# A change to a kernel

A Trainium2 kernel in raw Bass. Each change is traced through the code before it is run; then its result is given, and at the end why.

## The inputs

From the reference program:

~~~python
kernel_name = 'mk_hybrid_d1_jaxref_r8_df8f7e'
~~~

The reference program's inputs, by name, type and shape:

~~~text
L0_attn_a_hidden_state: float32 [4, 512, 128]
L0_attn_a_Wq: float32 [128, 32]
L0_attn_a_bq: float32 [32]
L0_attn_a_Wk: float32 [128, 32]
L0_attn_a_bk: float32 [32]
L0_attn_a_Wv: float32 [128, 32]
L0_attn_a_bv: float32 [32]
L0_attn_a_Wg: float32 [128, 32]
L0_attn_a_bg: float32 [32]
L0_attn_a_Wo: float32 [32, 128]
L0_attn_a_bo: float32 [128]
L0_attn_b_in_proj_w: float32 [128, 512]
L0_attn_b_conv_w: float32 [256, 4]
L0_attn_b_conv_b: float32 [256]
L0_attn_b_x_proj_w: float32 [256, 40]
L0_attn_b_dt_proj_w: float32 [8, 256]
L0_attn_b_dt_proj_b: float32 [256]
L0_attn_b_A_log: float32 [256, 16]
L0_attn_b_D_skip: float32 [256]
L0_attn_b_out_proj_w: float32 [256, 128]
L0_ffn_Wqkv: float32 [6, 128, 3072]
L0_ffn_q_scale: float32 [6, 64]
L0_ffn_k_scale: float32 [6, 64]
L0_ffn_Wo: float32 [6, 1024, 128]
L0_ffn_ln_g: float32 [6, 128]
L0_ffn_ln_b: float32 [6, 128]
L0_ffn_W1: float32 [6, 128, 682]
L0_ffn_b1: float32 [6, 682]
L0_ffn_W2: float32 [6, 341, 128]
L0_ffn_b2: float32 [6, 128]
~~~

## The kernel

This version passes the check below. Parts that the changes do not touch are left out, as marked.

~~~python
import numpy as np
import concourse.bass as bass
from concourse import mybir
from contextlib import ExitStack
F32 = mybir.dt.float32
F32R = mybir.dt.float32r
BF16 = mybir.dt.bfloat16
I32 = mybir.dt.int32
ALU = mybir.AluOpType
ACT = mybir.ActivationFunctionType
AX = mybir.AxisListType
P = 128
B, T, D = 4, 512, 128
EPS = 1e-5
DEPTH, HEADS, DH, WIN = 6, 16, 64, 32
INNER = HEADS * DH
# ... lines 17 to 20 left out
TILES = T // P
WPT = P // WIN
CH = 512
NCH = 3 * INNER // CH
HC = CH // DH
QKC = 2 * INNER // CH
WQ = 3 * INNER // 4
PHASE = DEPTH * B
# ... lines 29 to 32 left out
PAIRS = 16 * 16
# ... lines 34 to 36 left out
NST, DIN, RANK, CONV = 16, 256, 8, 4
BC = 2 * NST
SHIFT = 2 * (CONV - 1)
# ... lines 40 to 44 left out
def cnt(it, per_unit, j, k=0):
    return it * (TILES * per_unit) + (per_unit * j + k)
def wait(eng, sem, value):
    if isinstance(value, int) and value <= 0:
        return
    eng.wait_ge(sem, value)
def build(nc, a):
    ctx = ExitStack()
    with ctx:
        def sb(name, shape, dt=F32):
            return ctx.enter_context(nc.sbuf_tensor(name, shape, dt))
        def sem(name):
            return ctx.enter_context(nc.semaphore(name))
        xm = sb("x_main", [P, B, T])
        xpad = sb("x_ffn", [P, B, SHIFT + T])
        xf = xpad[:, :, SHIFT - 1:]
        ident = sb("ident", [P, P])
        center = sb("center", [P, P])
# ... lines 63 to 74 left out
        norm_sq = sb("norm_sq", [P, T])
        norm_cols = sb("norm_cols", [P, 3, TILES])
        psum = ctx.enter_context(nc.psum_tensor("psum", [P, 8, CH], F32))
# ... lines 78 to 83 left out
        zeroed = sem("zeroed")
        x_in = sem("x_in")
        x_tr = sem("x_tr")
        x_ready = sem("x_ready")
# ... lines 88 to 105 left out
        def fsb(name, shape, dt=F32):
            return fctx.enter_context(nc.sbuf_tensor(name, shape, dt))
# ... lines 108 to 113 left out
            m["sq"] = fsb("squares", [P, 2, CH])
# ... lines 115 to 124 left out
            m["kt"] = fsb("k_t", [P, HP, WIN + T])
# ... lines 126 to 145 left out
            gb["zero"] = fsb("gla_zero", [P, P])
# ... lines 147 to 149 left out
            gb["sq"] = fsb("gla_state_q", [P, RING, T])
# ... lines 151 to 155 left out
        def mamba_buffers():
            mb = {}
# ... lines 158 to 188 stand in the diff
        gs = {n: sem("g_" + n) for n in (
# ... lines 190 to 196 stand in the diff
            "xs_hi", "xs_lo", "wstaged", "whi_done", "wconv", "qkv_mm", "sq_done", "m_done", "red_done",
            "seed", "newton", "add_done", "rot_done", "v_ev", "vp0", "vp1", "vp2", "vp3", "pn_done", "oT_ev", "qkT_mm",
            "qkT_ev", "s_mm", "max_done", "sub_done", "den_sum", "exp1_done", "exp0_done", "den_done", "pT_mm", "pT_ev",
            "o_mm", "wo_in", "w1_in", "w2_in", "vec_in", "qks_in", "rots_done", "d1_mm", "d1_ev",
# ... lines 201 to 208 stand in the diff
                nc.tensor.wait_ge(S["xs_lo"], cnt(it, 1, u, 1))
                nc.tensor.wait_ge(S["wconv"], layer * B + B)
            if c < 2:
                wait(nc.tensor, S["v_ev"], cnt(it, 2, u, c - 1))
            else:
                wait(nc.tensor, S["sq_done"], cnt(it, QKC, u, c - 1))
                wait(nc.tensor, S["m_done"], cnt(it, QKC, u, c - 1))
            cols = slice(c * CH, (c + 1) * CH)
# ... lines 217 to 221 left out
        def pe_qk_t(it, u, after, groups):
            for g in groups:
                nc.tensor.wait_ge(S["rot_done"], cnt(it, QKC, u, g + 1))
# ... lines 225 to 246 left out
        def pe_scores(it, u, half):
# ... lines 248 to 255 left out
            for hp in range(4 * half, 4 * half + 4):
                for par in range(2):
                    rows = slice(64 * par, 64 * par + 64)
# ... lines 259 to 266 left out
        def pe_pv(it, u, half):
            for hp in range(4 * half, 4 * half + 4, 2):
                for w in range(WPT):
                    for j in range(2):
                        for par in range(2):
                            rows = slice(64 * par, 64 * par + 64)
# ... lines 273 to 296 left out
                nc.tensor.wait_ge(S["stream"], B + e + 1)
        def pe_wo(it, u, out=o_ps[0]):
# ... lines 299 to 344 left out
        def pe_tail_down(e):
            nc.tensor.wait_ge(S["hidden_done"], e + 1)
            for j, (_, n) in enumerate(DT_TILES):
                last = nc.tensor.matmul(tail_ps[1][0], m["w2"][:n, j, :], m["h"][:n, j, :], start=(j == 0), stop=(j == 2))
# ... lines 349 to 356 stand in the diff
                last = nc.tensor.matmul(out[:, t:t + 1], norm_sq[:, t * P:(t + 1) * P], mean[:, 0:1], start=True, stop=True)
            last.then_inc(N["var_mm"], 1)
        def pe_norm_spread(b, out):
            nc.tensor.wait_ge(N["diag"], b + 1)
            nc.tensor.matmul(out, mean[:, :], norm_sq[:, :], start=True, stop=True).then_inc(N["spread_mm"], 1)
        def pe_body(layer, j, mlp, ahead, norm=False):
            it = layer * B + j
            for u in range(TILES):
# ... lines 365 to 412 left out
                if ahead or u + 3 < TILES:
# ... lines 414 to 425 stand in the diff
                pe_body(layer, j, j > 0, True)
            for l in range(layer + 1, layer + DEPTH - 1):
                for j in range(B):
                    pe_body(l, j, True, True)
            for j in range(B):
                pe_body(layer + DEPTH - 1, j, True, j < B - 1, first == 0 and j == B - 1)
# ... lines 432 to 440 left out
        def act_square(it, u, c):
            nc.scalar.wait_ge(S["qkv_mm"], cnt(it, NCH, u, c + 1))
            wait(nc.scalar, S["red_done"], cnt(it, QKC, u, c - 1))
            nc.scalar.activation(m["sq"][:, c % 2, :], proj_ps[c % 2], ACT.Square).then_inc(S["sq_done"], 1)
        def act_v(it, u, c):
            nc.scalar.wait_ge(S["qkv_mm"], cnt(it, NCH, u, QKC + c + 1))
# ... lines 447 to 468 left out
        def act_probs_t(it, u):
            for g in range(2):
                nc.scalar.wait_ge(S["pT_mm"], cnt(it, 2, u, g + 1))
                wait(nc.scalar, S["o_mm"], cnt(it, 2, u - 1, 2))
                nc.scalar.activation(m["pt"][:, 4 * g:4 * g + 4, :], tr_ps[g].rearrange("p (i q) -> p i q", i=4),
                                     ACT.Copy).then_inc(S["pT_ev"], 1)
# ... lines 475 to 487 left out
        def act_center(e, src=o_ps[0]):
            nc.scalar.wait_ge(S["d2_mm"], e + 1)
            wait(nc.scalar, S["xn1"], e)
            nc.scalar.activation(ln_xc[:, :], src, ACT.Copy).then_inc(S["xc_ev"], 1)
            wait(nc.scalar, S["d5_mm"], e)
            nc.scalar.activation(ln_sq[:, :], src, ACT.Square).then_inc(S["xc_ev"], 1)
        def act_norm_square(b, src):
# ... lines 495 to 501 stand in the diff
            nc.scalar.activation(norm_cols[:, 0, :], src[:, 0:TILES], ACT.Identity, bias=eps_t[:, :]).then_inc(N["var"], 1)
            nc.scalar.activation(norm_cols[:, 1, :], src[:, 0:TILES], ACT.Ln, bias=eps_t[:, :]).then_inc(N["log"], 1)
            nc.scalar.wait_ge(N["log"], b + 1)
            nc.scalar.activation(norm_cols[:, 1, :], norm_cols[:, 1, :], ACT.Exp, scale=-0.5).then_inc(N["seed"], 1)
        def act_rstd(e, src=o_ps[1]):
            nc.scalar.wait_ge(S["d3_mm"], e + 1)
            wait(nc.scalar, S["hidden_done"], e)
            nc.scalar.activation(ln_rstd[:, :], src, ACT.Ln, bias=eps_t[:, :]).then_inc(S["logv_done"], 1)
            nc.scalar.wait_ge(S["logv_done"], e + 1)
            nc.scalar.activation(ln_rstd[:, :], ln_rstd[:, :], ACT.Exp, scale=-0.5).then_inc(S["rstd_done"], 1)
        def act_gelu(e, j, src=o_ps[1]):
# ... lines 513 to 520 left out
            nc.scalar.activation(m["gl"][:n, j % 2, :], src[:n, :], ACT.Gelu,
                                 bias=m["vec"][:n, 5 + j:6 + j]).then_inc(S["gelu_done"], 1)
# ... lines 523 to 528 stand in the diff
            k = it + B
            nc.scalar.wait_ge(S["wstaged"], (k + 1) * 16)
            nc.scalar.activation(m["wh"][:, (k // 4) % 2, bass.ds((k % 4) * WQ, WQ)], m["wst"][:, 0, :], ACT.Copy)\
                .then_inc(S["whi_done"], 1)
        def act_body(layer, j, mlp, ahead, more, norm=False):
            it = layer * B + j
            for u in range(TILES):
# ... lines 536 to 570 left out
                if norm and u == 2:
                    act_norm_seed(0, proj_ps[1])
                act_out_t(it, u)
                if ahead or u + 3 < TILES:
# ... lines 575 to 585 stand in the diff
                    act_xs(first, 2)
            act_qk_t(first, 0, range(4))
# ... lines 588 to 606 left out
        V = nc.vector
        def dve_tables(layer, half):
            V.wait_ge(S["qks_in"], (layer + 1) * 16)
            tiles = slice(2 * half, 2 * half + 2)
            wait(V, S["m_done"], (layer * B - 1) * (TILES * QKC) + (2 * half + 2) * QKC)
            V.tensor_tensor(m["rots"][:, tiles, :], m["rot"][:, tiles, :],
                            m["qks"][:, :].unsqueeze(1).to_broadcast([P, 2, 4 * DH]), ALU.mult)\
                .then_inc(S["rots_done"], 1)
        def dve_rotate(layer, j, u, chunks):
            it, t = layer * B + j, u % TILES
            if t % 2 == 0 and chunks[0] == 0:
                V.wait_ge(S["rots_done"], 2 * layer + (2 * ((j + u // TILES) // B) + t // 2 + 1))
            for c in chunks:
                o = 2 * DH * (c // 2)
                ps = proj_ps[c % 2].rearrange("p (h e) -> p h e", e=DH).unsqueeze(1).to_broadcast([P, 2, HC, DH])
                cos_sin = m["rots"][:, t, o:o + 2 * DH].rearrange("p (a e) -> p a e", a=2).unsqueeze(2)\
                    .to_broadcast([P, 2, HC, DH])
                V.wait_ge(S["sq_done"], cnt(it, QKC, u, c + 1))
                wait(V, S["add_done"], cnt(it, QKC, u, c - 1))
                V.tensor_tensor(m["mm"][:, c % 2, :, :].rearrange("p a (h e) -> p a h e", e=DH), ps, cos_sin, ALU.mult)\
                    .then_inc(S["m_done"], 1)
                V.tensor_reduce(m["ss"][:, HC * c:HC * c + HC],
                                m["sq"][:, c % 2, :].rearrange("p (h e) -> p h e", e=DH), AX.X, ALU.add)\
                    .then_inc(S["red_done"], 1)
# ... lines 631 to 666 left out
        def stream(b):
            return ((slice(0, 64), xf[0:64, b, 0:T]), (slice(64, 128), xf[64:128, b, 1:1 + T]))
        def dve_wo(it, u, src=o_ps[0]):
            b, at = (it + u // TILES) % B, u % TILES * P
            V.wait_ge(S["d1_mm"], cnt(it, 1, u, 1))
            low, high = xf[0:64, b, at:at + P], xf[64:128, b, 1 + at:1 + at + P]
            V.tensor_tensor(low, src[0:64, 0:P], low, ALU.add)
            V.tensor_tensor(high, src[64:128, 0:P], high, ALU.add).then_inc(S["d1_ev"], 1)
        def dve_norm(e):
# ... lines 676 to 681 left out
            V.tensor_scalar(m["xn"][:, :], m["xn"][:, :], m["vec"][:, 1:2], None, ALU.add).then_inc(S["xn2"], 1)
        def dve_hidden(e, j, src=o_ps[0]):
# ... lines 684 to 686 left out
            V.scalar_tensor_tensor(m["h"][:n, j, :], src[:n, :], m["vec"][:n, 2 + j:3 + j], m["gl"][:n, j % 2, :],
                                   ALU.add, ALU.mult).then_inc(S["hidden_done" if j == 2 else "h_done"], 1)
        def dve_down(e, src=o_ps[0]):
            V.wait_ge(S["d5_mm"], e + 1)
            V.wait_ge(S["d1_ev"], cnt(e, 1, TILES))
            for rows, x in stream(e % B):
                last_ = V.scalar_tensor_tensor(x, src[rows, :], m["vec"][rows, 8:9], x, ALU.add, ALU.add)
            last_.then_inc(S["stream"], 1)
        def dve_sum(b):
            V.wait_ge(S["stream"], PHASE + b + 1)
            for rows, x in stream(b):
                last = V.tensor_tensor(xm[rows, b, :], xm[rows, b, :], x, ALU.add)
            last.then_inc(x_ready, 1)
# ... lines 700 to 707 stand in the diff
                proj, nxt, prev = ahead or u + 2 < TILES, ahead or u + 1 < TILES, mlp or u > 0
                if proj:
                    dve_rotate(layer, j, u + 2, (0,))
# ... lines 711 to 743 left out
        def dve_weights(it):
# ... lines 745 to 747 left out
            hi = m["wh"][:, par, bass.ds(at, WQ)]
            V.tensor_scalar(hi, m["wst"][:, 0, :], 1.0, None, ALU.mult).then_inc(S["whi_done"], 1)
            V.wait_ge(S["whi_done"], k + 1)
            V.tensor_tensor(m["wl"][:, par, bass.ds(at, WQ)], m["wst"][:, 0, :], hi.bitcast(F32), ALU.subtract)\
# ... lines 752 to 763 stand in the diff
            for l in range(layer + 1, layer + DEPTH - 1):
                for j in range(B):
                    dve_body(l, j, True, True)
            for j in range(B):
                dve_body(layer + DEPTH - 1, j, True, j < B - 1, first == 0 and j == B - 1)
# ... lines 769 to 776 left out
        def pool_newton(it, u):
            n = [0]
            def link(ins):
                n[0] += 1
                ins.then_inc(S["newton"], 1)
                G.wait_ge(S["newton"], cnt(it, STEPS, u, n[0]))
            y, t_ = m["ny"][:, :], m["nt"][:, :]
            G.wait_ge(S["seed"], cnt(it, SEED, u, SEED))
            wait(G, S["rot_done"], cnt(it, QKC, u - 1))
# ... lines 786 to 794 left out
        def pool_xs(it, u):
            t, b = u % TILES, (it + u // TILES) % B
            G.wait_ge(S["xs_hi"], cnt(it, 1, u, 1))
            G.tensor_tensor(m["xl"][:, u % 2, :], xf[:, b, t * P:(t + 1) * P], m["xh"][:, u % 2, :].bitcast(F32),
                            ALU.subtract).then_inc(S["xs_lo"], 1)
# ... lines 800 to 825 left out
        def pool_norm(b):
            var, y, t_ = norm_cols[:, 0, :], norm_cols[:, 1, :], norm_cols[:, 2, :]
            G.wait_ge(N["var"], b + 1)
            G.wait_ge(N["seed"], b + 1)
            G.tensor_tensor(t_, y, y, ALU.mult).then_inc(N["newton"], 1)
            G.wait_ge(N["newton"], 4 * b + 1)
            G.tensor_tensor(t_, t_, var, ALU.mult).then_inc(N["newton"], 1)
            G.wait_ge(N["newton"], 4 * b + 2)
            G.tensor_scalar(t_, t_, -0.5 * P, 1.5 * P, ALU.mult, ALU.add).then_inc(N["newton"], 1)
            G.wait_ge(N["newton"], 4 * b + 3)
            G.tensor_tensor(y, y, t_, ALU.mult).then_inc(N["newton"], 1)
            G.wait_ge(N["newton"], 4 * b + 4)
            G.tensor_tensor(norm_sq[:, :].rearrange("p (t q) -> p t q", t=TILES),
                            ident[:, :].unsqueeze(1).to_broadcast([P, TILES, P]),
                            y.unsqueeze(2).to_broadcast([P, TILES, P]), ALU.mult).then_inc(N["diag"], 1)
        def pool_body(layer, j, ahead, more, norm=False):
            it = layer * B + j
            for u in range(TILES):
# ... lines 844 to 849 left out
                if norm and u == 3:
                    pool_norm(0)
                if u == 0 and more:
                    pool_weights(it)
# ... lines 854 to 863 stand in the diff
            for l in range(layer + 1, layer + DEPTH - 1):
                for j in range(B):
                    pool_body(l, j, True, True)
            for j in range(B):
                pool_body(layer + DEPTH - 1, j, j < B - 1, j < B - 1 or first == 0, first == 0 and j == B - 1)
        SP = nc.sync
        def sp_pairs(it, u):
            t = u % TILES
            SP.wait_ge(S["v_ev"], cnt(it, 2, u, 2))
            wait(SP, S["o_mm"], (it * TILES + (u - 2)) * 2)
            for par in range(2):
                for half in range(2):
                    for w in range(WPT):
# ... lines 877 to 880 left out
                        SP.dma_start(m["vp"][at:at + WIN, t, w, :],
                                     m["v"][WIN * src_w:WIN * src_w + WIN, slot, par, :])\
                            .then_inc(vp_sem[t], 16)
# ... lines 884 to 906 left out
        def sp_ffn(first):
# ... lines 908 to 931 left out
            for l in range(layer + 1, layer + DEPTH - 1):
                for j in range(B):
# ... lines 934 to 942 stand in the diff
            for b in range(B):
                nc.tensor.wait_ge(lnx_ev, 2 * (n + b + 1))
                for t in range(TILES):
                    last = nc.tensor.matmul(psum[:, B + b, t:t + 1], hidden[:, b % 3, t * P:(t + 1) * P], mean[:, 0:1],
                                            start=True, stop=True)
                last.then_inc(lnv_mm, 1)
            for b in range(B):
                nc.tensor.wait_ge(lnstd_done, n + b + 1)
                nc.tensor.wait_ge(ln_diag_done, n + b + 1)
# ... lines 952 to 958 stand in the diff
                    for rows, x in stream(b):
                        last = nc.scalar.activation(x, psum[rows, b, :], ACT.Copy)
                    last.then_inc(lnx_ev, 1)
                else:
                    nc.scalar.activation(xf[:, b, 1:1 + T], psum[:, b, :], ACT.Copy).then_inc(lnx_ev, 1)
                if b >= 3:
                    nc.scalar.wait_ge(lnv_mm, n + b - 2)
                nc.scalar.activation(hidden[:, b % 3, :], psum[:, b, :], ACT.Square).then_inc(lnx_ev, 1)
            for b in range(B):
                nc.scalar.wait_ge(lnv_mm, n + b + 1)
# ... lines 969 to 975 stand in the diff
                    for rows, x in stream(b):
                        last = V.tensor_tensor(x, x, psum[rows, B + b, :], ALU.mult)
                    last.then_inc(ln_done[stage], 1)
                else:
                    V.tensor_tensor(xf[:, b, 1:1 + T], xf[:, b, 1:1 + T], psum[:, B + b, :], ALU.mult)\
                        .then_inc(ln_done[stage], 1)
            for b in range(B):
                V.wait_ge(lnstd_done, n + b + 1)
                V.reciprocal(ln_cols[:, 1, b, :], ln_cols[:, 0, b, :]).then_inc(ln_rs, 1)
                if b >= 2:
                    scale(b - 2)
                V.wait_ge(ln_rs, n + b + 1)
                V.scalar_tensor_tensor(gelu[:, b % 2, :].rearrange("p (t q) -> p t q", t=TILES),
                                       ident[:, :].unsqueeze(1).to_broadcast([P, TILES, P]), float(P),
                                       ln_cols[:, 1, b, :].unsqueeze(2).to_broadcast([P, TILES, P]),
                                       ALU.mult, ALU.mult).then_inc(ln_diag_done, 1)
            scale(B - 2)
            scale(B - 1)
        def dve_add(stage):
            V.wait_ge(S["stream"], B + PHASE * stage)
# ... lines 996 to 1012 left out
            nc.tensor.wait_ge(gs["zero"], 1)
            nc.tensor.wait_ge(gs["proj_ev"], 4)
            nc.tensor.matmul(s_ps[0], gb["zero"][:, :], gb["v"][:, :], start=True, stop=False)
            def gather(v, r):
                nc.tensor.wait_ge(gs["sq"], v + 1)
# ... lines 1018 to 1036 left out
            nc.tensor.matmul(s_ps[0], gb["zero"][:, :], gb["v"][:, :], start=False, stop=True).then_inc(gs["sum_mm"], 1)
# ... lines 1038 to 1068 left out
        def dve_gla():
            V.memset(gb["zero"][:, :], 0.0).then_inc(gs["zero"], 1)
            V.wait_ge(gs["proj_ev"], 4)
            def one(v, r, first=False):
# ... lines 1073 to 1077 left out
                if not first:
                    V.wait_ge(gs["sq"], v - (RING - 1))
# ... lines 1080 to 1086 left out
            for b in range(B):
                V.wait_ge(gs["out_mm"], b + 1)
                V.scalar_tensor_tensor(xm[:, b, :], tr_ps[b % 2], gb["bo"][:, :], xm[:, b, :], ALU.add, ALU.add)\
                    .then_inc(x_ready, 1)
        def pool_gla():
            G.wait_ge(gs["proj_ev"], 4)
            def one(v, r, first=False):
# ... lines 1094 to 1096 left out
                G.tensor_tensor(gb["sq"][:, r, :], gb["st"][:, r, :], gb["q"][:, :], ALU.mult).then_inc(gs["sq"], 1)
            for r in range(RING):
                one(r, r, True)
            with nc.gpsimd.Fori(1, GK // RING) as i:
# ... lines 1101 to 1107 stand in the diff
        out_ps = front[1]
        bu_ps = [(mb_bu, mb_b[0]), (mb_bu, mb_b[1])]
        STEPS_M = B * NST
# ... lines 1111 to 1126 stand in the diff
                    T_.wait_ge(x_ready, 3 * B + b - 1)
            for k in taps:
                last = T_.matmul(front[j], mb["wt"][:, k, P * j:P * j + P], xpad[:, b, k:k + T],
                                 start=(k == 0), stop=(k == CONV - 1))
            if CONV - 1 in taps:
                last.then_inc(ms["conv_mm"], 1)
        def mb_gate(b, j):
            T_.wait_ge(ms["u_ev"], 2 * b + j + 1)
            T_.matmul(front[j], mb["win"][:, DIN + P * j:DIN + P * j + P], xf[:, b, 1:1 + T], start=True, stop=True)\
                .then_inc(ms["z_mm"], 1)
        def mb_x_proj(b):
            T_.wait_ge(ms["u_ev"], 2 * b + 2)
            T_.wait_ge(ms["z_ev"], 2 * b + 1)
            for j in range(2):
                last = T_.matmul(front[0], mb["xw"][:, j, :], mb["u"][:, j, :], start=(j == 0), stop=(j == 1))
            last.then_inc(ms["xd_mm"], 1)
        def mb_dt_proj(b, j):
            T_.wait_ge(ms["low"], b + 1)
            if j == 0:
                T_.wait_ge(ms["z_ev"], 2 * b + 2)
            else:
                T_.wait_ge(ms["rest"], b + 1)
            T_.matmul(dt_ps[j], mb["dtw"][:, P * j:P * j + P], mb["xdt"][:, :], start=True, stop=True)\
                .then_inc(ms["dt_mm"], 1)
        def mb_spread(s):
            b, n = divmod(s, NST)
            if n == 0:
                T_.wait_ge(ms["lo"], b + 1)
            if s >= 2:
                T_.wait_ge(ms["h"], 2 * s - 2)
            T_.matmul(mb_b[s % 2], mb["bc"][:, n, :], mb["parts"][:, b % 2, :], start=True, stop=True)\
                .then_inc(ms["b_mm"], 1)
            wait(T_, ms["c_ev"], s)
            T_.matmul(mb_c, mb["bc"][:, NST + n, :], mb["parts"][:, b % 2, :], start=True, stop=True)\
                .then_inc(ms["c_mm"], 1)
        def mb_skip(b):
            wait(T_, ms["yo"], 2 * b)
            for j in range(2):
                last = T_.matmul(mb_y[j], mb["skip"][:, j, :], mb["u"][:, j, :], start=True, stop=False)
            last.then_inc(ms["skip_mm"], 1)
        def mb_state_sum(s, j):
            T_.wait_ge(ms["hc"], 2 * s + j + 1)
            T_.matmul(mb_y[j], ident[:, :], mb["hc"][:, s % 2, j, :], start=False, stop=(s % NST == NST - 1))\
                .then_inc(ms["y_mm"], 1)
# ... lines 1171 to 1176 stand in the diff
        def pe_mamba():
            e = PHASE - 1
            pe_norm_center(1, proj_ps[0])
            mamba_in(T_)
            T_.wait_ge(ms["weights"], 3)
            T_.wait_ge(S["oT_ev"], cnt(PHASE, 2, 0) - 1)
            mb_conv(0, 0, (0, 1))
            T_.wait_ge(S["d1_ev"], cnt(PHASE, 1, 0) - 1)
# ... lines 1185 to 1189 left out
            T_.wait_ge(S["stream"], PHASE + B - 1)
# ... lines 1191 to 1204 left out
            pe_norm_spread(2, proj_ps[1])
            T_.wait_ge(N["centered"], 3)
            mb_spread(0)
            for s in range(STEPS_M):
                b, n = divmod(s, NST)
                if n == 1:
                    mb_skip(b)
# ... lines 1212 to 1224 stand in the diff
                        pe_norm_center(3, front[0])
                    if n == 1 and b == 0:
                        pe_norm_var(3, front[1])
                    if n == 2 and b == 0:
                        pe_norm_spread(3, front[1])
                    if n == (2 if b == 0 else 0):
                        if b == 0:
                            T_.wait_ge(N["centered"], B)
                        mb_conv(b + 1, 0, (0, 1))
                    if n == (3 if b == 0 else 2):
# ... lines 1235 to 1241 stand in the diff
                    if n == 6:
                        mb_gate(b + 1, 0)
                        mb_gate(b + 1, 1)
                        mb_x_proj(b + 1)
                    if n == 7:
                        mb_dt_proj(b + 1, 0)
# ... lines 1248 to 1254 stand in the diff
            wait(A_, ms["skip_mm"], b)
            wait(A_, ms["du"], 2 * b)
            for j in range(2):
                A_.activation(mb["u"][:, j, :], front[j], ACT.Silu, bias=mb["cols"][:, j, 0:1]).then_inc(ms["u_ev"], 1)
            wait(A_, ms["yo"], 2 * (b - 1))
            for j in range(2):
                A_.wait_ge(ms["z_mm"], 2 * b + j + 1)
                A_.activation(mb["zs"][:, b % 2, j, :], front[j], ACT.Silu).then_inc(ms["z_ev"], 1)
        def mb_first_part(b):
            A_.wait_ge(ms["xd_mm"], b + 1)
            wait(A_, ms["dt_mm"], 2 * b)
            A_.activation(mb["xdt"][:, :], front[0][0:RANK, :], ACT.Copy).then_inc(ms["low"], 1)
            wait(A_, ms["c_mm"], NST * (b - 1))
            A_.activation(mb["parts"][:, b % 2, :], front[0], ACT.Copy).then_inc(ms["hi"], 1)
        def mb_middle_part(b):
            A_.wait_ge(ms["rest"], b + 1)
            A_.activation(mb["parts"][64:P, b % 2, :], mb["rest"][64:P, :], ACT.Copy).then_inc(ms["mid"], 1)
# ... lines 1272 to 1302 left out
        def act_mamba():
# ... lines 1304 to 1309 left out
            A_.activation(mb["a"][:, :, :], mb["alog"][:, :, :], ACT.Exp).then_inc(ms["a1"], 1)
# ... lines 1311 to 1315 left out
            A_.wait_ge(ms["cols"], 2 + QUADS)
# ... lines 1317 to 1319 left out
            for i in range(QUADS):
                for j in range(2):
                    mb_quad(0, i, j)
                if i == 0:
                    act_norm_square(2, proj_ps[0])
                if i == 1:
                    act_norm_seed(2, proj_ps[1])
            for j in range(2):
                mb_relu_back(0, j)
# ... lines 1329 to 1334 stand in the diff
                    act_norm_seed(3, front[1])
                if b + 1 < B:
# ... lines 1337 to 1347 left out
                        mb_quad(b + 1, n - 10, 0)
                        mb_quad(b + 1, n - 10, 1)
# ... lines 1350 to 1355 stand in the diff
                V.memset(mb["quad"][:, i:i + 1], mid).then_inc(ms["cols"], 1)
            dve_wo(e, 3, s_ps[0])
            dve_norm(e)
            dve_norm_scale(1, proj_ps[1])
            mamba_in(V)
            V.tensor_scalar(mb["b2"][:, :], mb["cols"][:, :, 1], 2.0, None, ALU.mult).then_inc(ms["cols"], 1)
            V.wait_ge(ms["a1"], 1)
            V.tensor_scalar(mb["a"][:, :, :], mb["a"][:, :, :], -1.0, None, ALU.mult).then_inc(ms["cols"], 1)
            def rest_part(b):
                V.wait_ge(ms["hi"], b + 1)
                V.tensor_tensor(mb["rest"][64:P, :], front[0][64:P, :], mb["parts"][64:P, b % 2, :], ALU.subtract)\
                    .then_inc(ms["rest"], 1)
            def last_part(b):
                V.wait_ge(ms["mid"], b + 1)
                V.tensor_tensor(mb["parts"][96:P, b % 2, :], mb["rest"][96:P, :], mb["parts"][96:P, b % 2, :], ALU.subtract)\
                    .then_inc(ms["lo"], 1)
            def poly(b, i, j):
# ... lines 1373 to 1375 left out
                V.scalar_tensor_tensor(mb["pl"][:, j, :], dt_ps[j], LOG1P_QUADS[i][1], mb["pl" if i else "e"][:, j, :],
                                       ALU.add, ALU.mult).then_inc(ms["poly"], 1)
            def delta(b, j):
                V.wait_ge(ms["quad"], 2 * (QUADS + 1) * b + 2 * QUADS + j + 1)
                V.wait_ge(ms["poly"], 2 * QUADS * b + 2 * (QUADS - 1) + j + 1)
                wait(V, ms["da"], 2 * NST * (b - 1))
                V.scalar_tensor_tensor(mb["dl"][:, b % 2, j, :], mb["pl"][:, j, :], LOG1P_LEAD, dt_ps[j],
                                       ALU.mult, ALU.add).then_inc(ms["delta"], 1)
            def inputs(s):
                b, n = divmod(s, NST)
                V.wait_ge(ms["b_mm"], s + 1)
                for j in range(2):
# ... lines 1388 to 1391 left out
                    V.tensor_tensor(bu_ps[s % 2][j], mb_b[s % 2], mb["du"][:, b % 2, j, :], ALU.mult).then_inc(ms["bu"], 1)
            def scan(s):
                for j in range(2):
                    V.wait_ge(ms["bu"], 2 * s + j + 1)
                    V.wait_ge(ms["da"], 2 * s + j + 1)
# ... lines 1397 to 1411 stand in the diff
            dve_hidden(e, 2, tail_ps[2][0])
# ... lines 1413 to 1420 left out
            dve_norm_scale(2, proj_ps[1])
            for s in range(STEPS_M):
                b, n = divmod(s, NST)
                inputs(s)
                if b + 1 < B and n == 8:
                    rest_part(b + 1)
# ... lines 1427 to 1446 stand in the diff
                            mb["win"][:, 0:DIN].unsqueeze(1).to_broadcast([P, CONV, DIN]), ALU.mult)\
                .then_inc(ms["weights"], 1)
            for j in range(2):
                G.tensor_tensor(mb["skip"][:, j, :], ident[:, :], mb["cols"][:, j, 2:3].to_broadcast([P, P]), ALU.mult)\
                    .then_inc(ms["weights"], 1)
        def pool_mamba():
            def du(b, j):
                G.wait_ge(ms["delta"], 2 * b + j + 1)
                wait(G, ms["bu"], 2 * NST * (b - 1))
# ... lines 1456 to 1461 left out
            for s in range(STEPS_M):
                b, n = divmod(s, NST)
                G.wait_ge(ms["c_ev"], s + 1)
                for j in range(2):
                    G.wait_ge(ms["h"], 2 * s + j + 1)
# ... lines 1467 to 1472 stand in the diff
                    du(b + 1, 0)
# ... lines 1474 to 1477 left out
        xrows = m["qk"][:, :, :].rearrange("p u n -> p (u n)")[:, 0:2 * 1024].rearrange("p (n c) -> p n c", c=D)
        @block.sync
        def _(sp):
            sp.dma_start(xrows, xin).then_inc(x_in, 16)
            for dst, name in CONSTS:
                sp.dma_start(dst[:], a[name]).then_inc(consts, 16)
# ... lines 1484 to 1486 left out
            sp.wait_ge(x_ready, 2 * B)
            sp.dma_start(m["rot"][:], a["rot"]).then_inc(rot_in, 16)
# ... lines 1489 to 1491 left out
            sp.wait_ge(out_ev, 4)
            sp.dma_start(xout, xrows).then_inc(out_st, 16)
            sp.wait_ge(out_st, 16)
        @block.tensor
        def _(pe):
            pe.wait_ge(consts, 16 * len(CONSTS))
            pe.wait_ge(x_in, 16)
            for g in range(B):
                if g >= 2:
                    pe.wait_ge(x_ready, g - 1)
# ... lines 1502 to 1504 left out
            pe_ln(0)
            pe_gla()
# ... lines 1507 to 1513 stand in the diff
                if g >= 2:
                    pe.wait_ge(out_ev, g - 1)
                for i in range(4):
                    last = nc.tensor.transpose(tr_ps[g % 2][:, i * P:(i + 1) * P], xm[:, g, i * P:(i + 1) * P], ident[:, :])
                last.then_inc(out_tr, 1)
        @block.scalar
        def _(act):
            act.wait_ge(zeroed, 3)
            act_ln(0)
            act_gla()
# ... lines 1524 to 1531 stand in the diff
                nc.scalar.activation(xrows[:, 4 * g:4 * g + 4, :], tr_ps[g % 2].rearrange("p (i c) -> p i c", i=4),
                                     ACT.Copy).then_inc(out_ev, 1)
        def dve_ffn_start(n, stage):
            V.memset(m["kt"][:, :, 0:WIN], 0.0).then_inc(zeroed, 1)
            V.wait_ge(rot_in, 16)
            V.wait_ge(ln_done[stage], B)
            V.wait_ge(zeroed, 3 + n)
        @block.vector
        def _(dve):
            V.memset(xpad[:, :, 0:SHIFT], 0.0).then_inc(zeroed, 1)
            V.memset(eps_t[:, :], EPS).then_inc(zeroed, 1)
            V.memset(rsq_3kk[:, :], 3.0 * RSQ_K ** 2).then_inc(zeroed, 1)
            for g in range(B):
                V.wait_ge(x_tr, g + 1)
                V.tensor_copy(xm[:, g, :], tr_ps[g % 2]).then_inc(x_ready, 1)
            dve_weights(-4)
            dve_weights(-3)
            dve_ln(0)
            dve_weights(-2)
            dve_weights(-1)
            dve_gla()
            dve_ln(1)
# ... lines 1554 to 1561 stand in the diff
        def _(pool):
            pool_gla()
            pool_ffn(0)
            pool_mamba()
            pool_ffn(PHASE)
def constants():
# ... lines 1568 to 1589 left out
    onehot[:WIN] = np.tile(np.eye(WIN), (1, WPT))[:, None, :]
# ... lines 1591 to 1594 left out
    bc = np.zeros((P, BC, P), np.float32)
# ... lines 1596 to 1598 left out
    return {"gla_pick": pick, "mb_bc_pick": bc.astype(bf), "rot": np.ascontiguousarray(rot), "maskrow": np.tile(maskrow.reshape(64, CH), (2, 1)).astype(bf),
            "onehot": np.tile(onehot, (2, 1, 1)).astype(bf), "ident": np.eye(P, dtype=np.float32),
            "center": (np.eye(P) - 1.0 / P).astype(np.float32), "mean": np.full((P, P), 1.0 / P, np.float32)}
def layout(inputs):
# ... lines 1603 to 1634 left out
    x_w[:, BC:] = np.tile(h["x_proj_w"][:, RANK:], (1, P // BC - 1))
# ... lines 1636 to 1653 left out
~~~

## The check

Each version is built for the chip and then run in the instruction-level simulator with its race detector on. The run must end, and the outputs must be finite and agree with the reference within bounds. A version can fail by a data race, a semaphore race, a deadlock, NaN or inf, wrong values, a read of memory that it has not written, or a refusal by the build. The simulator fills memory that was never written with NaN and refuses most reads of bytes that still belong to an earlier tile. The race detector takes semaphore waits and drains, with what follows from them, as order. Queue order serves between TensorE's matmuls and transposes, except in the row-tile case below; on another engine it does not order a compute instruction's write after an earlier compute instruction's read, whatever the distance. It also counts as data races, when nothing orders them, two engines on one PSUM bank and 32-partition quadrant, reads included; two matmuls from different row tiles of one tiling mode into one bank and quadrant; and two Pool instructions in which different Q7 cores both read or both write the same 16 partitions, the cores being counted from each operand's start partition. A wait on an engine's compute instruction covers its earlier compute instructions. Most reads of SBUF or PSUM bytes last written under another tensor's name are refused, padding included.

## Change 1, to the kernel above

~~~diff
--- before.py
+++ after.py
@@ -158,31 +158,31 @@
             mb["win"] = fsb("mb_in_w", [P, 2 * DIN])
             mb["taps"] = fsb("mb_taps", [P, CONV, DIN])
             mb["wt"] = mb["taps"]
+            mb["xw"] = fsb("mb_x_w", [P, 2, P])
+            mb["dtw"] = fsb("mb_dt_w", [RANK, DIN])
+            mb["skip"] = fsb("mb_skip_diag", [P, 2, P])
             mb["cols"] = fsb("mb_cols", [P, 2, 3])
             mb["b2"] = fsb("mb_dt_bias2", [P, 2])
             mb["quad"] = fsb("mb_quad", [P, QUADS])
-            mb["skip"] = fsb("mb_skip_diag", [P, 2, P])
-            mb["xw"] = fsb("mb_x_w", [P, 2, P])
-            mb["dtw"] = fsb("mb_dt_w", [RANK, DIN])
             mb["alog"] = fsb("mb_alog", [P, 2, NST])
-            mb["a"] = fsb("mb_a", [P, 2, NST])
-            mb["wout"] = fsb("mb_out_w", [P, 2, D])
-            mb["bc"] = fsb("mb_bc_pick", [P, BC, P], BF16)
-            mb["zs"] = fsb("mb_z", [P, 2, 2, T])
-            mb["u"] = fsb("mb_u", [P, 2, T])
             mb["rest"] = fsb("mb_rest", [P, T])
             mb["xdt"] = mb["rest"][0:RANK, :]
-            mb["parts"] = fsb("mb_parts", [P, 2, T], BF16)
             mb["rl"] = fsb("mb_dt_relu", [P, 2, T])
             mb["ab"] = fsb("mb_dt_abs", [P, 2, T])
             mb["e"] = fsb("mb_dt_exp", [P, 2, T])
+            mb["a"] = fsb("mb_a", [P, 2, NST])
+            mb["bc"] = fsb("mb_bc_pick", [P, BC, P], BF16)
             mb["pl"] = fsb("mb_poly", [P, 2, T])
+            mb["u"] = fsb("mb_u", [P, 2, T])
             mb["dl"] = fsb("mb_delta", [P, 2, 2, T])
             mb["du"] = fsb("mb_du", [P, 2, 2, T])
             mb["da"] = fsb("mb_decay", [P, 2, 2, T])
             mb["h"] = fsb("mb_h", [P, 2, 2, T])
+            mb["parts"] = fsb("mb_parts", [P, 2, T], BF16)
             mb["c"] = fsb("mb_c", [P, 2, T])
+            mb["zs"] = fsb("mb_z", [P, 2, 2, T])
             mb["hc"] = fsb("mb_hc", [P, 2, 2, T])
+            mb["wout"] = fsb("mb_out_w", [P, 2, D])
             mb["yo"] = fsb("mb_y", [P, 2, T])
             return mb
         mb = mamba_buffers()
@@ -190,7 +190,7 @@
             "in", "zero", "proj_mm", "proj_ev", "spread_sel", "gather_sel", "vb_mm", "kv", "st", "sq", "sum_mm", "o_ev",
             "out_mm")}
         ms = {n: sem("m_" + n) for n in (
-            "in", "zero", "a1", "cols", "weights", "conv_mm", "u_ev", "z_mm", "z_ev", "xd_mm", "hi", "low", "rest", "mid",
+            "in", "wout", "zero", "a1", "cols", "weights", "conv_mm", "u_ev", "z_mm", "z_ev", "xd_mm", "hi", "low", "rest", "mid",
             "lo", "dt_mm", "relu", "abs", "exp", "quad", "poly", "delta", "du", "da", "b_mm", "c_mm", "c_ev", "bu", "h", "hc",
             "skip_mm", "y_mm", "yo", "out_mm")}
         S = {n: sem(n) for n in (
@@ -201,8 +201,8 @@
             "d2_mm", "xc_ev", "d3_mm", "logv_done", "rstd_done", "xn1", "xn2", "d4_mm",
             "gelu_done", "h_done", "hidden_done", "d5_mm", "stream")}
         N = {n: sem("norm_" + n) for n in (
-            "center_mm", "sq", "centered", "var_mm", "var", "log", "seed", "newton", "diag", "spread_mm")}
-        ln_done = [sem("ln0_done"), S["stream"], sem("ln2_done"), sem("ln3_done")]
+            "center_mm", "sq", "centered", "done", "var_mm", "var", "log", "seed", "newton", "diag", "spread_mm")}
+        ln_done = [sem("ln0_done"), S["stream"]]
         vp_sem = [S["vp0"], S["vp1"], S["vp2"], S["vp3"]]
         def pe_proj(it, u, c, layer):
             if c == 0:
@@ -349,8 +349,8 @@
             last.then_inc(S["d5_mm"], 1)
         def pe_norm_center(b, out):
             nc.tensor.wait_ge(x_ready, 2 * B + b + 1)
-            wait(nc.tensor, ln_done[2], b)
-            nc.tensor.matmul(out, center[:, :], xm[:, b, :], start=True, stop=True).then_inc(N["center_mm"], 1)
+            wait(nc.tensor, N["done"], b)
+            nc.tensor.matmul(out, center[:, :], xm[:, b % B, :], start=True, stop=True).then_inc(N["center_mm"], 1)
         def pe_norm_var(b, out):
             nc.tensor.wait_ge(N["sq"], b + 1)
             for t in range(TILES):
@@ -414,12 +414,25 @@
                     pe_proj(it, u + 3, 1, three)
         def pe_ffn(first):
             last, layer = first + PHASE - 1, first // B
+            second = first == PHASE
+            if second:
+                nc.tensor.wait_ge(ms["h"], 2 * STEPS_M)
             for u in range(2):
                 for c in range(NCH):
+                    if second and u == 0 and c == 3:
+                        mb_out(B - 1)
+                    if second and u == 1 and c == 2:
+                        pe_norm_center(2 * B - 1, front[0])
+                    if second and u == 1 and c == 4:
+                        pe_norm_var(2 * B - 1, front[1])
                     pe_proj(first, u, c, layer)
+            if second:
+                pe_norm_spread(2 * B - 1, front[1])
             pe_qk_t(first, 0, False, range(4))
             pe_scores(first, 0, 0)
             pe_scores(first, 0, 1)
+            if second:
+                nc.tensor.wait_ge(N["done"], 2 * B)
             pe_proj(first, 2, 0, layer)
             pe_proj(first, 2, 1, layer)
             for j in range(B):
@@ -495,7 +508,12 @@
             nc.scalar.wait_ge(N["center_mm"], b + 1)
             wait(nc.scalar, N["spread_mm"], b)
             nc.scalar.activation(norm_sq[:, :], src, ACT.Square).then_inc(N["sq"], 1)
-            nc.scalar.activation(xf[:, b, 1:1 + T], src, ACT.Copy).then_inc(N["centered"], 1)
+            if b < B:
+                last = nc.scalar.activation(xf[:, b, 1:1 + T], src, ACT.Copy)
+            else:
+                for rows, x in stream(b % B):
+                    last = nc.scalar.activation(x, src[rows, :], ACT.Copy)
+            last.then_inc(N["centered"], 1)
         def act_norm_seed(b, src):
             nc.scalar.wait_ge(N["var_mm"], b + 1)
             wait(nc.scalar, N["diag"], b)
@@ -523,6 +541,8 @@
         def act_xs(it, u):
             t, b = u % TILES, (it + u // TILES) % B
             wait(nc.scalar, S["qkv_mm"], cnt(it, NCH, u - 1))
+            if PHASE <= it + u // TILES < PHASE + B:
+                nc.scalar.wait_ge(N["done"], B + b + 1)
             nc.scalar.wait_ge(S["stream"], it + u // TILES + 1)
             nc.scalar.activation(m["xh"][:, u % 2, :], xf[:, b, t * P:(t + 1) * P], ACT.Copy).then_inc(S["xs_hi"], 1)
         def act_weights(it):
@@ -575,11 +595,16 @@
                     act_square(it, u + 3, 1)
         def act_ffn(first):
             last = first + PHASE - 1
-            act_xs(first, 0)
-            act_xs(first, 1)
+            if first == 0:
+                act_xs(first, 0)
+                act_xs(first, 1)
             for u in range(2):
                 for c in range(QKC):
                     act_square(first, u, c)
+                    if first == PHASE and u == 1 and c == 1:
+                        act_norm_square(2 * B - 1, front[0])
+                    if first == PHASE and u == 1 and c == 3:
+                        act_norm_seed(2 * B - 1, front[1])
                 for c in range(2):
                     act_v(first, u, c)
                 if u == 0:
@@ -700,8 +725,13 @@
         def dve_norm_scale(b, rs):
             V.wait_ge(N["spread_mm"], b + 1)
             V.wait_ge(N["centered"], b + 1)
-            V.memset(xpad[0:64, b, SHIFT - 1:SHIFT], 0.0).then_inc(ms["zero"], 1)
-            V.tensor_tensor(xf[:, b, 1:1 + T], xf[:, b, 1:1 + T], rs, ALU.mult).then_inc(ln_done[2], 1)
+            if b < B:
+                V.memset(xpad[0:64, b, SHIFT - 1:SHIFT], 0.0).then_inc(ms["zero"], 1)
+                last = V.tensor_tensor(xf[:, b, 1:1 + T], xf[:, b, 1:1 + T], rs, ALU.mult)
+            else:
+                for rows, x in stream(b % B):
+                    last = V.tensor_tensor(x, x, rs[rows, :], ALU.mult)
+            last.then_inc(N["done"], 1)
         def dve_body(layer, j, mlp, ahead, norm=False):
             it = layer * B + j
             for u in range(TILES):
@@ -752,12 +782,24 @@
                 .then_inc(S["wconv"], 1)
         def dve_ffn(first):
             last, layer = first + PHASE - 1, first // B
-            dve_tables(layer, 0)
-            dve_tables(layer, 1)
-            dve_rotate(layer, 0, 0, range(QKC))
+            if first == 0:
+                dve_tables(layer, 0)
+                dve_tables(layer, 1)
+                dve_rotate(layer, 0, 0, range(QKC))
+            else:
+                dve_rotate(layer, 0, 0, (0,))
+                mb_gated(B - 1)
+                V.wait_ge(ms["yo"], 2 * B)
+                V.memset(m["kt"][:, :, 0:WIN], 0.0).then_inc(zeroed, 1)
+                dve_rotate(layer, 0, 0, (1, 2))
+                mb_residual(B - 1)
+                dve_rotate(layer, 0, 0, (3,))
+                V.wait_ge(zeroed, 5)
             dve_rnorm(first, 0)
             dve_rotate(layer, 0, 1, range(QKC))
             dve_rnorm(first, 1)
+            if first == PHASE:
+                dve_norm_scale(2 * B - 1, front[1])
             dve_softmax_in(first, 0)
             for j in range(B):
                 dve_body(layer, j, j > 0, True)
@@ -854,10 +896,13 @@
         def pool_ffn(first):
             layer = first // B
             G.wait_ge(zeroed, 3)
-            pool_xs(first, 0)
-            pool_xs(first, 1)
+            if first == 0:
+                pool_xs(first, 0)
+                pool_xs(first, 1)
             pool_rotate(first, 0, False, False)
             pool_xs(first, 2)
+            if first == PHASE:
+                pool_norm(2 * B - 1)
             pool_rotate(first, 1, False, False)
             for j in range(B):
                 pool_body(layer, j, True, True)
@@ -934,9 +979,8 @@
                     body(l, j, True, True, True, True)
             for j in range(B):
                 body(layer + DEPTH - 1, j, True, j < B - 1, j < B - 1 or first == 0, False)
-        LN_ORDER = {0: 0, 1: 1, 3: 2}
         def pe_ln(stage):
-            n = LN_ORDER[stage] * B
+            n = stage * B
             nc.tensor.wait_ge(x_ready, (stage + 1) * B)
             for b in range(B):
                 nc.tensor.matmul(psum[:, b, :], center[:, :], xm[:, b, :], start=True, stop=True).then_inc(lnc_mm, 1)
@@ -952,7 +996,7 @@
                 nc.tensor.matmul(psum[:, B + b, :], mean[:, :], gelu[:, b % 2, :], start=True, stop=True)\
                     .then_inc(ln_spread, 1)
         def act_ln(stage):
-            n = LN_ORDER[stage] * B
+            n = stage * B
             for b in range(B):
                 nc.scalar.wait_ge(lnc_mm, n + b + 1)
                 if stage % 2:
@@ -969,7 +1013,7 @@
                 nc.scalar.activation(ln_cols[:, 0, b, :], psum[:, B + b, 0:TILES], ACT.Sqrt, bias=eps_t[:, :])\
                     .then_inc(lnstd_done, 1)
         def dve_ln(stage):
-            n = LN_ORDER[stage] * B
+            n = stage * B
             def scale(b):
                 V.wait_ge(ln_spread, n + b + 1)
                 if stage % 2:
@@ -1101,7 +1145,7 @@
                 for r in range(RING):
                     one(RING * i + r, r)
         MB_IN = (("win", "mb_in_w"), ("cols", "mb_cols"), ("xw", "mb_x_w"), ("dtw", "mb_dt_w"),
-                 ("alog", "mb_alog"), ("wout", "mb_out_w"), ("bc", "mb_bc_pick"))
+                 ("alog", "mb_alog"), ("bc", "mb_bc_pick"))
         mb_b, mb_c, mb_bu, mb_y = (psum[:, 0, :], psum[:, 1, :]), psum[:, 3, :], psum[:, 2, :], (psum[:, 4, :], psum[:, 5, :])
         front = (psum[:, 6, :], psum[:, 7, :])
         dt_ps = (front[1], front[0])
@@ -1111,16 +1155,19 @@
         def sp_mamba(sp):
             sp.wait_ge(S["qkT_mm"], cnt(PHASE, 4, 0))
             sp.wait_ge(S["rot_done"], cnt(PHASE, QKC, 0))
+            sp.wait_ge(vp_sem[TILES - 1], PHASE * PAIRS)
             sp.dma_start(mb["taps"][:], a["mb_taps"].to_broadcast([P, CONV, DIN])).then_inc(ms["in"], 16)
             for dst, name in MB_IN:
                 sp.dma_start(mb[dst][:], a[name]).then_inc(ms["in"], 16)
+            sp.wait_ge(S["o_mm"], cnt(PHASE, 2, 0))
+            sp.dma_start(mb["wout"][:], a["mb_out_w"]).then_inc(ms["wout"], 16)
         def mamba_in(eng):
             eng.wait_ge(ms["in"], (len(MB_IN) + 1) * 16)
         T_ = nc.tensor
         def mb_conv(b, j, taps):
             if 0 in taps:
                 T_.wait_ge(ms["zero"], b + 1)
-                T_.wait_ge(ln_done[2], b + 1)
+                T_.wait_ge(N["done"], b + 1)
             if 0 in taps and b > 0:
                 T_.wait_ge(ms["delta"], 2 * b)
                 if j == 1 and b > 1:
@@ -1171,6 +1218,7 @@
         def mb_out(b):
             T_.wait_ge(ms["yo"], 2 * b + 2)
             T_.wait_ge(ms["delta"], 2 * min(b + 2, B))
+            T_.wait_ge(ms["wout"], 16)
             for j in range(2):
                 last = T_.matmul(out_ps, mb["wout"][:, j, :], mb["yo"][:, j, :], start=(j == 0), stop=(j == 1))
             last.then_inc(ms["out_mm"], 1)
@@ -1212,13 +1260,19 @@
                 if s > 0:
                     mb_state_sum(s - 1, 0)
                 if s == 0:
-                    T_.wait_ge(ln_done[2], 3)
+                    T_.wait_ge(N["done"], 3)
                 if s + 1 < STEPS_M:
                     mb_spread(s + 1)
                 if s > 0:
                     mb_state_sum(s - 1, 1)
                 if n == 1 and b > 0:
                     mb_out(b - 1)
+                if b == B - 1 and n in (2, 6, 10):
+                    pe_norm_center(B + n // 4, front[0])
+                if b == B - 1 and n in (3, 7, 11):
+                    pe_norm_var(B + n // 4, front[1])
+                if b == B - 1 and n in (5, 9, 13):
+                    pe_norm_spread(B + n // 4 - 1, front[1])
                 if b + 1 < B:
                     if n == 0 and b == 0:
                         T_.wait_ge(ms["delta"], 2)
@@ -1235,7 +1289,7 @@
                         mb_conv(b + 1, 0, (2, 3))
                     if n == (4 if b == 0 else 3):
                         if b == 0:
-                            T_.wait_ge(ln_done[2], B)
+                            T_.wait_ge(N["done"], B)
                         mb_conv(b + 1, 1, (0, 1))
                     if n == (5 if b == 0 else 4):
                         mb_conv(b + 1, 1, (2, 3))
@@ -1248,7 +1302,6 @@
                         mb_dt_proj(b + 1, 1)
             mb_state_sum(STEPS_M - 1, 0)
             mb_state_sum(STEPS_M - 1, 1)
-            mb_out(B - 1)
         A_ = nc.scalar
         def mb_silu(b):
             A_.wait_ge(ms["conv_mm"], 2 * b + 2)
@@ -1329,6 +1382,13 @@
             for s in range(STEPS_M):
                 b, n = divmod(s, NST)
                 mb_decay(s)
+                if b == B - 1 and n in (3, 7, 11):
+                    act_norm_square(B + n // 4, front[0])
+                if b == B - 1 and n in (4, 8, 12):
+                    act_norm_seed(B + n // 4 - 1, front[1])
+                if s == STEPS_M - 3:
+                    act_xs(PHASE, 0)
+                    act_xs(PHASE, 1)
                 if s == 1:
                     act_norm_square(3, front[0])
                 if s == 2:
@@ -1350,6 +1410,15 @@
                     if n == 14:
                         mb_relu_back(b + 1, 0)
                         mb_relu_back(b + 1, 1)
+        def mb_gated(b):
+            V.wait_ge(ms["z_ev"], 2 * b + 2)
+            wait(V, ms["out_mm"], b)
+            for j in range(2):
+                V.wait_ge(ms["y_mm"], 2 * NST * b + 2 * (NST - 1) + j + 1)
+                V.tensor_tensor(mb["yo"][:, j, :], mb_y[j], mb["zs"][:, b % 2, j, :], ALU.mult).then_inc(ms["yo"], 1)
+        def mb_residual(b):
+            V.wait_ge(ms["out_mm"], b + 1)
+            V.tensor_tensor(xm[:, b, :], xm[:, b, :], out_ps, ALU.add).then_inc(x_ready, 1)
         def dve_mamba():
             e = PHASE - 1
             for i, (mid, _) in enumerate(LOG1P_QUADS):
@@ -1397,15 +1466,8 @@
                     wait(V, ms["hc"], 2 * s + j - 3)
                     V.tensor_tensor_scan(mb["h"][:, s % 2, j, :], mb["da"][:, s % 2, j, :], bu_ps[s % 2][j], 0.0,
                                          ALU.mult, ALU.add).then_inc(ms["h"], 1)
-            def gated(b):
-                V.wait_ge(ms["z_ev"], 2 * b + 2)
-                wait(V, ms["out_mm"], b)
-                for j in range(2):
-                    V.wait_ge(ms["y_mm"], 2 * NST * b + 2 * (NST - 1) + j + 1)
-                    V.tensor_tensor(mb["yo"][:, j, :], mb_y[j], mb["zs"][:, b % 2, j, :], ALU.mult).then_inc(ms["yo"], 1)
-            def residual(b):
-                V.wait_ge(ms["out_mm"], b + 1)
-                V.tensor_tensor(xm[:, b, :], xm[:, b, :], out_ps, ALU.add).then_inc(x_ready, 1)
+            dve_tables(DEPTH, 0)
+            dve_tables(DEPTH, 1)
             dve_hidden(e, 0, tail_ps[0][0])
             dve_hidden(e, 1, tail_ps[1][0])
             rest_part(0)
@@ -1427,20 +1489,20 @@
                 if b + 1 < B and n == 9:
                     last_part(b + 1)
                 scan(s)
+                if b == B - 1 and n in (5, 9, 13):
+                    dve_norm_scale(B + n // 4 - 1, front[1])
                 if s == 2:
                     dve_norm_scale(3, front[1])
                 if b > 0 and n == 0:
-                    gated(b - 1)
+                    mb_gated(b - 1)
                 if b > 0 and n == 2:
-                    residual(b - 1)
+                    mb_residual(b - 1)
                 if b + 1 < B and n in (10, 11, 12, 13):
                     poly(b + 1, n - 10, 0)
                     poly(b + 1, n - 10, 1)
                 if b + 1 < B and n == 14:
                     delta(b + 1, 0)
                     delta(b + 1, 1)
-            gated(B - 1)
-            residual(B - 1)
         def pool_mamba_weights():
             mamba_in(G)
             G.tensor_tensor(mb["wt"][:, :, :], mb["taps"][:, :, :],
@@ -1467,6 +1529,11 @@
                     wait(G, ms["y_mm"], 2 * s + j - 3)
                     G.tensor_tensor(mb["hc"][:, s % 2, j, :], mb["h"][:, s % 2, j, :], mb["c"][:, s % 2, :], ALU.mult)\
                         .then_inc(ms["hc"], 1)
+                if b == B - 1 and n in (3, 7, 11):
+                    pool_norm(B + n // 4)
+                if s == STEPS_M - 3:
+                    pool_xs(PHASE, 0)
+                    pool_xs(PHASE, 1)
                 if s == 1:
                     pool_norm(3)
                 if b + 1 < B and n == NST - 2:
@@ -1507,7 +1574,6 @@
             pe_ln(1)
             pe_ffn(0)
             pe_mamba()
-            pe_ln(3)
             pe_ffn(PHASE)
             for g in range(B):
                 pe.wait_ge(x_ready, 4 * B + g + 1)
@@ -1524,8 +1590,6 @@
             act_ln(1)
             act_ffn(0)
             act_mamba()
-            act_ln(3)
-            act.wait_ge(ln_done[3], B)
             act_ffn(PHASE)
             for g in range(B):
                 act.wait_ge(out_tr, g + 1)
@@ -1554,8 +1618,6 @@
             dve_ffn_start(1, 1)
             dve_ffn(0)
             dve_mamba()
-            dve_ln(3)
-            dve_ffn_start(2, 3)
             dve_ffn(PHASE)
             dve_add(2)
         @block.gpsimd
~~~

### Trace

1. The hunks in order.
 - mamba_buffers: same buffers, new allocation order in a region shared with the attention buffers.
 - Semaphores: `ms["wout"]` and `N["done"]` are new; `ln_done` loses stages 2 and 3.
 - pe_norm_center: waits on `N["done"]`, reads `xm[:, b % B, :]`; b now runs 0 to 7.
 - pe_ffn: a second-pass prologue with `mb_out(3)` and norm 7 on `front`.
 - act_norm_square, dve_norm_scale: for b >= 4 they use the two half-stream views.
 - act_xs: an extra `N["done"]` wait. act_ffn, pool_ffn: first xs calls move into the mamba loop.
 - dve_ffn: second pass takes gated(3), the `kt` memset and residual(3); tables move into dve_mamba.
 - pe_ln, act_ln, dve_ln: n = stage * B.
 - sp_mamba: two waits and a separate `wout` DMA.
 - mb_conv, mb_out: renamed wait and the `wout` wait.
 - pe_mamba, act_mamba, dve_mamba, pool_mamba: norms 4, 5, 6 inside batch 3, on `front[0]` (bank 6) and `front[1]` (bank 7).
 - Main blocks: LN stage 3 and `dve_ffn_start(2, 3)` removed.

2. Buffer order. Does some early write (`rots`, `xh`, `xl`) land on a live mamba buffer? The attention buffers' sizes stand mostly in lines left out, so the overlaps cannot be formed. `kt` is visibly treated as overlapped: its memset waits `V.wait_ge(ms["yo"], 2 * B)`. No verdict is drawn from layout.

3. Count of `zeroed`. The three start memsets give 3, `dve_ffn_start(1, 1)` gives 4, and the new memset gives 5. `V.wait_ge(zeroed, 5)` is met exactly.

4. Count of `x_ready`. Loading gives 4, GLA 8, dve_sum 12, then residuals 0 to 3 give 13, 14, 15, 16. pe_norm_center(b) waits 2B + b + 1, so norms 4, 5, 6, 7 wait 13, 14, 15, 16. Each gets its own batch's finished `xm`. The final `4 * B + g + 1` remains 17 onward, which agrees.

5. Loop indices in batch 3 (s = 48 to 63). Center at n = 2, 6, 10 gives B + n // 4 = 4, 5, 6. Var and square at 3, 7, 11 give the same. Seed at 4, 8, 12 and spread and scale at 5, 9, 13 give B + n // 4 - 1 = 4, 5, 6. Pool's norm at 3, 7, 11 matches. The counters `sq`, `centered`, `diag`, `spread_mm` and `done` continue past 4 in order.

6. xs waits. act_xs(PHASE, 0) needs `N["done"]` >= 5, set by scale(4) on DVE at s = 53, while ACT asks at s = 61. `S["stream"]` needs PHASE + 1, and the first pass leaves PHASE + B. Nothing cyclic appears there.

7. Overwriting `xf` for batch 0 in norm 4: could PE still be reading it for conv(0) or gate(0)? ACT waits `N["center_mm"]` >= 5, and a wait on a compute instruction covers that engine's earlier compute instructions, so those PE reads are behind it. DVE's scale(0) is behind center 4 through `N["done"]`.

8. Bank 6 at n = 2. center(4) writes `front[0]`, which is also `dt_ps[1]`. Its last DVE reader is delta(3, 1). mb_out(2), issued on PE at b = 3, n = 1, waits `ms["delta"]` >= 2 * min(4, 4) = 8, so every delta is done. delta itself waits on `quad` up to its last count for that batch, which covers the printed ACT chain. Bank 6 is free.

9. Bank 7 at n = 3. `out_ps = front[1]`. At s = 49 PE runs mb_out(2), writing bank 7. DVE consumes it in mb_residual(2) at b = 3, n = 2, s = 50: `V.tensor_tensor(xm[:, b, :], xm[:, b, :], out_ps, ALU.add).then_inc(x_ready, 1)`, bringing `x_ready` to 15. PE next writes bank 7 at s = 51 with pe_norm_var(4, front[1]). Does anything put the residual before it?

10. PE's waits up to that write:
 - center(4) at s = 50: `x_ready` >= 13 (residual 0) and `N["done"]` >= 4. Neither reaches 15.
 - At s = 51, state_sum(50, 0) and (50, 1): `hc` >= 101 and 102, which need scan(50).
 - spread(52): `h` >= 2 * 52 - 2 = 102, again scan(50), and `c_ev` >= 52.
 - pe_norm_var(4): `N["sq"]` >= 5 only.
 On DVE the order within s = 50 is `inputs(s)`, `scan(s)`, then `mb_residual(b - 1)`. The residual is after scan(50), so `h` = 102 says nothing about it.

11. Does the ACT chain carry it? The square for norm 4 waits `N["center_mm"]` >= 5 and `spread_mm` >= 4, after mb_decay(51), whose body is left out. For that route to help, decay(51) or the `c` copy for s = 51 would have to wait for `x_ready` 15 or a DVE instruction after the residual. The next DVE instructions there are inputs(51) and scan(51); scan(51) waits `ms["da"]` and so itself needs decay(51). A dependence of decay on inputs(51) has no printed purpose, since decay and the `c` copy use neither `mb_b` nor `mb_bu`. The Pool chain gives `hc` for step 50, again only scan(50).

12. Cross-check against existing use of the bank. mb_conv(b, 1), which also rewrites `front[1]` at n = 3, carries `T_.wait_ge(x_ready, 3 * B + b - 1)`: conv(3, 1) during batch 2 waits 14, which is residual(1). In batch 3 no conv runs, and center(4) supplies 13 where residual(2) is 15. Thus bank 7, all quadrants, is written by TensorE with no order against VectorE's read. The Trainium skill's PSUM page says two engines on one bank and quadrant at once collide, reads included, and that the hardware does not arbitrate.

13. Norms 5 and 6. center(5) waits `N["done"]` >= 5; scale(4) is on DVE after residual(2), so var(5) is ordered. Norm 6 likewise.

14. Second pass. mb_out(3) on bank 7 follows `ms["h"]` >= 128, and scan(63) comes after scale(6) at s = 61. var(7) follows center(7), whose wait of 16 is residual(3). That reuse closes; step 9's does not.

15. `wout`. The DMA increments its own semaphore by 16 and mb_out waits 16. `MB_IN` has six names plus taps, and `mamba_in` waits 7 * 16 = 112. The counts hold.

16. Weighing: one definite unordered pair remains, pe_norm_var(4) against mb_residual(2) on bank 7, met at s = 50 to 51, ahead of PE's second-pass code. Its order depends on no printed wait, so the race detector is expected to report it whatever the timing. The residual doubt is decay's unseen body and the unseen layout. The forecast is a data race.

Verdict before the run: it fails with a data race (chance of passing: 12 in 100).

### Result

The version failed with a data race.

~~~text
PsumBankConflict: PSUM bank conflict (core 0): PE WRITE(psum) and the earlier DVE READ(psum) both use PSUM bank 7, partitions 0-31, and nothing orders them: the earlier instruction is DVE instruction #2498 and engine PE is only synchronized with DVE instructions through #2497.
Prior Instruction I-64993 : DVE TensorTensor wait:S[m_out_mm]>=3 out=[dt.float32@x_main_set+1024:[[2048, 128], [1, 512]]] in=[dt.float32@x_main_set+1024:[[2048, 128], [1, 512]], dt.float32@psum_set+3584:[[4096, 128], [1, 512]]] op=AluOpType.add  update:S[x_ready]++1
Current Instruction I-25520 :  PE Matmult wait:S[norm_sq]>=5 out=[dt.float32@psum_set+3584:[[4096, 128], [1, 1]]] in=[dt.float32@mean_set:[[128, 128], [1, 1]], dt.float32@norm_sq_set:[[512, 128], [1, 128]]] start_tensor_calc=True stop_tensor_calc=True tile_size=(128, 128) tile_position=(0, 0) 
~~~

## Trying a fix

Steps 9 to 12 found it: DVE #2498 is `mb_residual(2)` reading bank 7, the PE matmul waiting `norm_sq` >= 5 is `pe_norm_var(4, front[1])`. PE knows DVE only through #2497, scan(50). The write must wait for `x_ready` 15, as `4 * B - 1` gives.

~~~diff
--- before.py
+++ after.py
@@ -1271,4 +1271,5 @@
                     pe_norm_center(B + n // 4, front[0])
                 if b == B - 1 and n in (3, 7, 11):
+                    T_.wait_ge(x_ready, 4 * B - 1)
                     pe_norm_var(B + n // 4, front[1])
                 if b == B - 1 and n in (5, 9, 13):
~~~

Residual 2 raises `x_ready` to 15, so the new wait puts its bank 7 read before the write. It needs only `mb_out(2)`, issued at s = 49, and spread(50), so no cycle forms. Norms 5 and 6 find 15 already reached. What the race may have hidden is later: the second pass's bank reuse and the reordered buffers, whose overlaps rest on left-out lines. The printed waits there close, which favours a pass. Chance of passing: 82 in 100.

The patched version passed the check.

The run confirms that no conflict is left that the check sees; the patched version was not run on a chip. The patch cures the fault and keeps the whole change. It holds norm 4's variance matmuls, and the PE work queued behind them, until residual 2 is done. The forecast's "It needs only `mb_out(2)`, issued at s = 49, and spread(50)" is false: the residual follows `scan(50)`, which also waits on `ms["da"]` and `ms["hc"]`. PE's `h` >= 102 already requires that scan, so no cycle arises.

## Why change 1 failed

The rule that decides is the check's rule on one PSUM bank and quadrant, also on the Trainium skill's PSUM page: a TensorE write and a VectorE read there collide, unarbitrated, with an error and mostly wrong reads. A chip would be exposed wherever the two overlap. Before the change, batch 3's next write to bank 7 was `mb_out(3)`, whose wait on `ms["yo"]` needed `gated(3)`, behind residual 2 on DVE.

The trace in hindsight. The forecast was right, for the real cause. Steps 9 and 10 decided it, and both hold.

Step 11 rested on `mb_decay`, whose body is left out; the message settles it, since PE is synchronized only through the instruction before the residual. Step 2 left the buffer layout open; the patched version passes with the same layout, so the check finds no fault there, which settles nothing about the chip. Steps 13 and 14, which closed the later norms and the second pass, are borne out by that pass.

To carry over. When new matmuls are put into a PSUM bank and quadrant that another engine reads, check that a wait, direct or through other engines, puts the TensorE write behind the last of those reads. A semaphore raised by an instruction issued just before that read on the reader's queue does not cover it.
